# A change to a kernel

A Trainium2 kernel in raw Bass. Each change is traced through the code before it is run; then its result is given, and at the end why.

## The inputs

From the reference program:

~~~python
kernel_name = 'mk_decoder_postln_d2_seqx_r8_49f7e9'
~~~

The reference program's inputs, by name, type and shape:

~~~text
x: float32 [8, 56, 256]
ctx_2048: float32 [8, 1500, 256]
mask_BxS2_ik0: int32 [8, 1500]
L0_attn_Wq: float32 [256, 2048]
L0_attn_bq: float32 [2048]
L0_attn_Wk: float32 [256, 2048]
L0_attn_bk: float32 [2048]
L0_attn_Wv: float32 [256, 2048]
L0_attn_bv: float32 [2048]
L0_attn_Wo: float32 [2048, 256]
L0_attn_bo: float32 [256]
L0_xattn_Wq: float32 [256, 256]
L0_xattn_bq: float32 [256]
L0_xattn_Wkv: float32 [256, 512]
L0_xattn_bkv: float32 [512]
L0_xattn_Wp: float32 [256, 256]
L0_xattn_bp: float32 [256]
L0_ffn_w1: float32 [256, 256]
L0_ffn_w3: float32 [256, 256]
L0_ffn_w2: float32 [256, 256]
L0_ffn_wr: float32 [8, 256]
L1_attn_Wq: float32 [256, 256]
L1_attn_bq: float32 [256]
L1_attn_Wk: float32 [256, 256]
L1_attn_bk: float32 [256]
L1_attn_Wv: float32 [256, 256]
L1_attn_bv: float32 [256]
L1_attn_Wo: float32 [256, 256]
L1_attn_bo: float32 [256]
L1_xattn_Wq: float32 [256, 256]
L1_xattn_bq: float32 [256]
L1_xattn_Wk: float32 [256, 256]
L1_xattn_bk: float32 [256]
L1_xattn_Wv: float32 [256, 256]
L1_xattn_bv: float32 [256]
L1_xattn_Wo: float32 [256, 256]
L1_xattn_bo: float32 [256]
L1_xattn_ln_gamma: float32 [256]
L1_xattn_ln_beta: float32 [256]
L1_xattn_residual_scale: float32 []
L1_ffn_gate_weight: float32 [8, 256]
L1_ffn_gate_up_weights: float32 [8, 352, 256]
L1_ffn_down_weights: float32 [8, 256, 176]
L1_ffn_shared_gate_up: float32 [704, 256]
L1_ffn_shared_down: float32 [256, 352]
~~~

## The kernel

This version passes the check below. Parts that the changes do not touch are left out, as marked.

~~~python
from contextlib import ExitStack
import numpy as np
import concourse.bass as bass
from concourse import mybir
from concourse.alu_op_type import AluOpType as ALU
F32 = mybir.dt.float32
BF16 = mybir.dt.bfloat16
F16 = mybir.dt.float16
I16 = mybir.dt.int16
I32 = mybir.dt.int32
U32 = mybir.dt.uint32
ACT = mybir.ActivationFunctionType
AX = mybir.AxisListType
B, T, D, S = 8, 56, 256, 1500
TOKENS = B * T
TP = 2 * T
TT = TOKENS // TP
C2 = D // 128
KEYS = B * S
KP = 125
KT = KEYS // KP
H = 16
HD = D // H
DH0 = 128
EPS = 1e-5
LN255 = float(np.log(255.0))
MASKED = -1e30
E, F, FS = 8, 176, 352
UNIT = 2 * KP
V_STEP = 2
UNITS = KEYS // UNIT
PAIRS = H // 2
BLOCK = 500
BLOCKS = KEYS // BLOCK
TILES_PER_BLOCK = BLOCK // KP
LAG = 2
PRODUCT_LAG = 2
CUTS = 7
CHUNKS = 4
CHUNK = KEYS // CHUNKS
CHUNK_LOADS = 6
SPLIT_SCALE = 16.0
UNSCALE = 1.0 / (SPLIT_SCALE * SPLIT_SCALE)
ROUND_AT = 1024.0
# ... lines 45 to 50 stand in the diff
        self.held = []
    def sem(self, name):
        self.held.append(self.nc.alloc_semaphore(name))
        return self.held[-1]
    def renew_sems(self):
        with self.nc.Block() as block:
            @block.gpsimd
            def _(pool):
                for sem in self.held:
                    pool.sem_clear(sem)
        for sem in self.held:
            self.nc.release_semaphore(sem)
        self.held = []
    def sems(self, prefix, names):
        return {n: self.sem(f"{prefix}_{n}") for n in names.split()}
def linker(engine, sem, before=0):
    done = [before]
    def link(instruction):
        done[0] += 1
        instruction.then_inc(sem, 1)
        engine.wait_ge(sem, done[0])
    return link
def bcast(ap, shape):
    return ap.broadcast_to(shape)
NORM_SEMS = "var_ready std_ready x_ready xT_psum xT_ready"
def norm_vector(nc, dve, link, k, s, y):
    link(nc.vector.tensor_tensor(k.sum[:], y, k.res[:], ALU.add))
    for t in range(TT):
        last = nc.vector.bn_stats(k.stats[:, t, :], k.sum[:, t, :])
    link(last)
    for t in range(TT):
        last = nc.vector.bn_aggr(k.mv[:, t, :], k.stats[:, t, :])
    last.then_inc(s["var_ready"], 1)
    dve.wait_ge(s["std_ready"], 1)
    link(nc.vector.reciprocal(k.rstd[:], k.std[:]))
    for t in range(TT):
        last = nc.vector.tensor_scalar(k.x_tok[:, t, :], k.sum[:, t, :], k.mv[:, t, 0:1],
                                       k.rstd[:, t:t + 1], ALU.subtract, ALU.mult)
    last.then_inc(s["x_ready"], 1)
def norm_scalar(nc, act, k, s, xT_psum):
    act.wait_ge(s["var_ready"], 1)
    nc.scalar.activation(k.std[:], k.mv[:, :, 1], ACT.Sqrt, bias=EPS).then_inc(s["std_ready"], 1)
# ... lines 93 to 134 left out
def attention_vector(nc, dve, k, s, add_term, sc):
# ... lines 136 to 140 left out
    for g in range(GROUPS + 1):
# ... lines 142 to 150 left out
        if g >= 1:
# ... lines 152 to 156 left out
            nc.vector.tensor_tensor(k.prob[:, i % 2], k.expo[:, i % 2],
                                    bcast(k.row[:, i % 2, 8:12].unsqueeze(2), [TP, 4, TP]),
                                    ALU.mult).then_inc(s["p_ready"], 1)
def attention_scalar(nc, act, k, s, pt, o, place_output):
    for g in range(GROUPS + 3):
        if g < GROUPS:
# ... lines 163 to 165 left out
            for j in range(4):
                last = nc.scalar.activation(k.expo[:, g % 2, j], k.shift[:, g % 2, j], ACT.Exp,
                                            bias=k.row[:, g % 2, j:j + 1],
# ... lines 169 to 181 left out
def attention_buffers(nc, ctx, k):
    buffer = lambda name: ctx.enter_context(nc.sbuf_tensor(f"{name}_{k.phase}", [TP, 2, 4, TP], F32))
    k.shift, k.expo, k.prob, k.probT = buffer("shift"), buffer("expo"), buffer("prob"), buffer("probT")
    k.row = ctx.enter_context(nc.sbuf_tensor(f"row_{k.phase}", [TP, 2, 12], F32))
def layer0_attention(nc, k, d):
    k.phase = "a0"
    with ExitStack() as ctx:
# ... lines 189 to 203 left out
        ps = ctx.enter_context(nc.psum_tensor("a0_ps", [128, 8, 512], F32))
        s = k.sems("a0", "kv_w kv_bias kv_split kv_rows x wqk0 wqk1 wqk2 wqk3 wv wo bias qk_ready q_evac k_evac v_ready v_evac idm mask res y q_pair "
# ... lines 206 to 208 left out
        with nc.Block() as block:
            @block.sync
            def _(sp):
                sp.dma_start(k.x_T[:], d["x_T"].rearrange("(c p) n -> p c n", p=128)).then_inc(s["x"], 16)
                for i in range(4):
                    of = slice(i * 4 * DH0, (i + 1) * 4 * DH0)
                    for n, name in enumerate(("a0_Wq", "a0_Wk")):
                        sp.dma_start(w[:, n, :, of], d[name].rearrange("(c p) n -> p c n", p=128)[:, :, of])\
# ... lines 217 to 304 left out
            def _(act):
                act.dma_start(bqk[:], d["a0_bqk"]).then_inc(s["bias"], 16)
                act.dma_start(bv[:], d["a0_bv"].partition_broadcast(TP)).then_inc(s["bias"], 16)
                act.dma_start(bo[:], d["a0_bo"].partition_broadcast(TP)).then_inc(s["bias"], 16)
                act.dma_start(k.x_tok[:], d["x"].rearrange("(t p) n -> p t n", p=TP)).then_inc(s["bias"], 16)
                act.wait_ge(s["bias"], 64)
                for h in range(H):
                    act.wait_ge(s["qk_ready"], 2 * h + 1)
                    nc.scalar.activation(q_T[:, :, h], ps[:, 2 * (h % 2), 0:TOKENS], ACT.Identity,
                                         bias=bqk[:, 0, h:h + 1]).then_inc(s["q_evac"], 1)
                def place_output(g, bank):
                    h = 4 * (g % 4)
                    return nc.scalar.activation(
                        o_T[:, h:h + 4, (g // 4) * TP:(g // 4 + 1) * TP],
                        bank[:, 0:4 * TP].rearrange("p (j t) -> p j t", j=4), ACT.Copy)
                attention_scalar(nc, act, k, s, pt, o, place_output)
                norm_scalar(nc, act, k, s, ps[:, 0:2, 0:TOKENS])
            @block.vector
            def _(dve):
                link = linker(dve, s["res"])
                dve.wait_ge(s["bias"], 64)
                link(nc.vector.tensor_tensor(k.res[:], k.x_tok[:],
                                             bcast(bo[:].unsqueeze(1), [TP, TT, D]), ALU.add))
                for h in range(H):
                    dve.wait_ge(s["qk_ready"], 2 * h + 2)
                    nc.vector.tensor_scalar(k_T[:, h, :], ps[:, 2 * (h % 2) + 1, 0:TOKENS],
                                            bqk[:, 1, h:h + 1], None, ALU.add).then_inc(s["k_evac"], 1)
                for i in range(TT * 4):
                    t, n = i // 4, i % 4
                    dve.wait_ge(s["v_ready"], i + 1)
                    nc.vector.tensor_tensor(v[:, t, n * 512:(n + 1) * 512], ps[0:TP, 4 + i % 2, :],
                                            bv[:, n * 512:(n + 1) * 512], ALU.add).then_inc(s["v_evac"], 1)
                dve.wait_ge(s["mask"], 1)
                def add_term(g, out, scores):
                    return nc.vector.scalar_tensor_tensor(
                        out, scores[0:TP, 0:4 * TP].rearrange("p (j t) -> p j t", j=4), float(1.0 / np.sqrt(DH0)),
                        bcast(mask[:].unsqueeze(1), [TP, 4, TP]), ALU.mult, ALU.add)
                attention_vector(nc, dve, k, s, add_term, sc)
                dve.wait_ge(s["y"], 1)
                norm_vector(nc, dve, link, k, s, y)
def load_keys(sp, k, pair, chunk):
    at = slice(chunk * CHUNK, (chunk + 1) * CHUNK)
    for side in range(2):
        h = 2 * pair + side
        for j, part in enumerate(K_PARTS):
            if part is not None:
                row = 64 * side + 16 * j
                sp.dma_start(k.kx[row:row + 16, pair % 2, at], k.k_parts[part, h * HD:(h + 1) * HD, at])\
                    .then_inc(k.kx_loaded[pair % 2][chunk], 16)
TIMES = (PAIRS + 1) * BLOCKS + LAG
SIDE_FROM, SIDE_EARLY, SIDE_LATE = 4, 20, 6
SIDE_MID = 4 * (UNITS - SIDE_EARLY - SIDE_LATE)
SIDE_PLACES = ("pair", 0), ("one", 0), ("score", 3), ("one", 1)
ORDER = (("score", 0), ("score", 1), ("pair", 0), ("product", 0), ("one", 0), ("pair", 2), ("score", 2), ("score", 3),
         ("mixed", 0), ("product", 1), ("one", 1))
def second(T):
    return T - (BLOCKS + LAG)
def side_halves(T):
    mid, late = BLOCKS + LAG + 1, T - PAIRS * BLOCKS
    if SIDE_FROM <= T < SIDE_FROM + SIDE_EARLY:
        return [4 * (T - SIDE_FROM) + i for i in range(4)]
    if mid <= T < PAIRS * BLOCKS:
        return [4 * SIDE_EARLY + i for i in range(SIDE_MID)
                if T == mid + i * (PAIRS * BLOCKS - mid) // SIDE_MID]
    if 0 <= late < 4 * SIDE_LATE:
        return [4 * (UNITS - SIDE_LATE) + late]
    return []
def folded_pair(T):
    pair, at = divmod(second(T) - BLOCKS - 2, BLOCKS)
    return pair if at == 0 and 0 <= pair < PAIRS - 1 else None
def steps(T):
    scoring, again = T < PAIRS * BLOCKS, 0 <= second(T) < PAIRS * BLOCKS
    sides = side_halves(T)
    for what, i in ORDER:
        if what in ("pair", "one", "mixed") and scoring or what in ("score", "product") and again:
            yield what, i
        if (what, i) == ("pair", 0) and T % BLOCKS == 1 and 0 < T // BLOCKS <= PAIRS:
            yield "maxima", T // BLOCKS - 1
        if (what, i) in SIDE_PLACES and sides:
            yield "side", sides.pop(0)
    if folded_pair(T) is not None:
        yield "fold", folded_pair(T)
def ring_places():
    at, n = {}, 0
    for T in range(TIMES):
        for what, i in steps(T):
            if what in ("pair", "one", "mixed"):
                at[what, T, i] = n
                n += 2 if what == "pair" else 1
            elif what in ("maxima", "side", "fold"):
                at[what, i] = n
                n += 1
    at["fold", PAIRS - 1] = n
    return at
def layer0_cross_attention(nc, k, d):
    with ExitStack() as ctx:
        sb = lambda n, sh, dt=F32: ctx.enter_context(nc.sbuf_tensor(n, sh, dt))
        SLOTS = 6
# ... lines 403 to 405 left out
        kx = k.kx
# ... lines 407 to 437 left out
        ones_row = sb("c0_onesrow", [16, BLOCK], F16)
        top = sb("c0_top", [128, 2, 7, BLOCKS])
        row = sb("c0_row", [128, 3, 7])
        row_parts = sb("c0_rowparts", [128, 2, 7, 3], F16)
        offset = sb("c0_offset", [KP, TOKENS], F16)
        total = sb("c0_total", [KP, 32])
        fold = sb("c0_fold", [128, 2 * (HD + 1)])
        late = lambda np_, at, n: values[0:np_, KT * D // 2 + at:KT * D // 2 + at + n]
        expo = late(KP, 0, 5376).rearrange("p (s a n) -> p s a n", s=SLOTS, a=2)
        probs = late(KP, 5376, 2688).bitcast(F16).rearrange("p (s a n) -> p s a n", s=SLOTS, a=2)
        groups_out = late(128, 8064, 896).rearrange("p (s n) -> p s n", s=2)
        out = late(TP, 8960, 1088).rearrange("p (g t a e) -> p g t a e", g=PAIRS, t=TT, a=2)
        scaled = late(TP, 10048, 1024).rearrange("p (g t a e) -> p g t a e", g=PAIRS, t=TT, a=2)
        inv = late(TP, 11072, PAIRS * TT * 2)
        ctx_rows = late(TP, 11136, 1024).rearrange("p (t n) -> p t n", t=TT)
        ctx_T = late(128, 0, 896).rearrange("p (c n) -> p c n", c=C2)
        v_sums = parts[0:KP].rearrange("p s i c n -> p (s i c n)")[:, 0:6 * 2 * D]\
            .rearrange("p (g a n) -> p g a n", g=6, a=2)
        w = k.sum_all[:, 0:2 * D].rearrange("p (c n) -> p c n", c=C2)
        bias = k.sum_all[0:TP, 2 * D:3 * D]
        side_w = k.shared_w[:].rearrange("p (i c n) -> p i c n", i=2, c=C2)
        side_bk = sb("c0_sidebk", [128, C2])
        side_bv = k.shared_rows
        side_k = k_back_all[:, 0:4 * UNIT].rearrange("p (s c n) -> p s c n", s=2, c=C2)
        side_v = halves_all[0:KP, 0:4 * H * (HD + 1)].rearrange("p (s t h e) -> p s t h e", s=2, t=2, e=HD + 1)
        ps = ctx.enter_context(nc.psum_tensor("c0_ps", [128, 8, 512], F32))
        cs = k.sems("b0", "ones ones_row l0 l1 l2 kv k_max v_unit v_seen v_read k_scale k_inv k_int k_float k_back hi lo kT "
                   "placed stored vlink vzero v_reduced v_scale v_inv v_times v_int v_steps "
                   "q_load q q_link q_halves q_turned q_out q_stored")
        s = k.sems("c0", "side_w side_l0 side_l1 side_st0 side_st1 side_ones qx qx_zero q_mixed kx_ones w const "
                   "given taken rows link scored2 exp rounded vlink pv pv_sb tail ctx ctxT ctxT_sb y "
                   + NORM_SEMS)
        loaded = [cs["l0"], cs["l1"], cs["l2"]]
        ctx_src = d["ctx_T"].rearrange("(c p) n -> p c n", p=128)
        kd = k.k_parts
        turned = ps[:, 6:8, :].bitcast(F16).rearrange("p b (i c j n) -> p b i c j n", i=2, c=C2, j=2)
        q_ps = ps[0:TP, 6:8, :].rearrange("p b (t n) -> p (b t) n", n=D)
        q_turned = ps[:, 6:8, :].bitcast(F16)[:, :, 0:C2 * TOKENS].rearrange("p i (c n) -> p i c n", c=C2)
        side_loaded, side_stored = (s["side_l0"], s["side_l1"]), (s["side_st0"], s["side_st1"])
# ... lines 477 to 483 stand in the diff
                for u in range(IN_LOOP):
                    step(r, u)
                    if (r, u) in after:
                        after[r, u]()
            with engine.Fori(2, ROUNDS) as r:
                for u in range(IN_LOOP):
                    step(r, u)
            flush(ROUNDS)
        def behind(work, r, u, lag):
            if u >= lag:
                work(r, u - lag)
            elif not (isinstance(r, int) and r == 0):
                work(r - 1, u - lag + IN_LOOP)
        def wait_unit(engine, sem, r, u, lag=0, per_unit=1):
            if isinstance(r, int) and r * IN_LOOP + u < lag:
                return
            engine.wait_ge(sem, per_unit * (r * IN_LOOP + (u - lag + 1)))
        with nc.Block() as block:
            @block.sync
            def _(sp):
                def load_unit(m):
                    if m >= 2:
                        sp.wait_ge(s["taken"], place["side", 4 * (m - 2) + 3] + 1)
                    sp.dma_start(rows[:, m % 2], ctx_src[:, :, m * UNIT:(m + 1) * UNIT])\
                        .then_inc(side_loaded[m % 2], 16)
                def max_rows_of_ones(slot):
                    for side in range(2):
                        row = 64 * side + MAX_ROW
                        sp.dma_start(kx[row:row + 16, slot, :].rearrange("p (b n) -> p b n", n=BLOCK),
                                     bcast(ones_row[:].unsqueeze(1), [16, BLOCKS, BLOCK])).then_inc(s["kx_ones"], 16)
                def load(r, u):
                    wait_unit(sp, cs["kv"], r, u, 3)
                    sp.dma_start(rows[:, u % 3], ctx_src[:, :, bass.ds(r * (IN_LOOP * UNIT) + u * UNIT, UNIT)])\
                        .then_inc(loaded[u % 3], 16)
                def store(r, u):
                    if u % 2 == 0:
                        return
                    wait_unit(sp, cs["placed"], r, u)
                    if not (isinstance(r, int) and r == 0 and u == 1):
# ... lines 523 to 567 left out
                def load_projection():
                    sp.wait_ge(cs["v_times"], KT // V_STEP)
                    sp.dma_start(w, d["c0_Wp"].rearrange("(c p) n -> p c n", p=128)).then_inc(s["w"], 16)
                    sp.dma_start(bias, d["c0_bp"].partition_broadcast(TP)).then_inc(s["w"], 16)
                for T in range(TIMES):
                    for part in side_halves(T):
# ... lines 574 to 576 left out
                        sp.wait_ge(s["taken"], place["side", part] + 1)
# ... lines 578 to 596 left out
            def _(pool):
                nc.gpsimd.memset(ones_row[:], 1.0 / UNSCALE).then_inc(cs["ones_row"], 1)
# ... lines 599 to 604 left out
                        bcast(k_scale[:, u % 3, :].rearrange("p (j h) -> p j h", j=2).unsqueeze(3),
                              [KP, 2, H, HD]), ALU.mult).then_inc(cs["k_back"], 1)
                def low(r, u):
                    wait_unit(pool, cs["hi"], r, u)
                    nc.gpsimd.tensor_tensor(halves[:, u % 3, 1], k_back[:, u % 3], halves[:, u % 3, 0],
                                            ALU.subtract).then_inc(cs["lo"], 1)
                def step(r, u):
                    behind(scale_back, r, u, 1)
                    behind(low, r, u, 1)
                def flush(r):
                    behind(scale_back, r, 0, 1)
                    behind(low, r, 0, 1)
                rounds(pool, step, flush)
                for i in range(4):
                    pool.wait_ge(s["const"], i + 1)
                    of = slice((i % 2) * wide, (i % 2 + 1) * wide)
                    nc.gpsimd.affine_select(out=fold[:, of], in_=fold[:, of], compare_op=ALU.not_equal, fill=1.0,
                                            base=-32 * i, pattern=[[-1, wide]], channel_multiplier=1)\
                        .then_inc(s["const"], 1)
                pool.wait_ge(s["const"], 5)
                pool.wait_ge(cs["v_seen"], UNITS)
                nc.gpsimd.partition_all_reduce(v_reduced, v_max, KP, bass.bass_isa.ReduceOp.absmax)\
                    .then_inc(cs["v_reduced"], 1)
                pool.wait_ge(cs["v_inv"], 1)
                link = linker(pool, s["vlink"])
                def sum_values(group):
                    pool.wait_ge(cs["v_steps"], 8 * group + 8)
                    if group == 0:
                        pool.wait_ge(cs["stored"], (UNITS // 2) * 32)
                    tiles = v_steps[:, 16 * group:16 * group + 16, :].rearrange("p (j a) n -> p j a n", a=2)
                    link(nc.gpsimd.tensor_tensor(v_sums[:, group], tiles[:, 0], tiles[:, 1], ALU.add))
                    for j in range(2, 8):
                        link(nc.gpsimd.tensor_tensor(v_sums[:, group], v_sums[:, group], tiles[:, j], ALU.add))
                for i in range(KT // V_STEP):
                    at = v_rows[:, i * V_STEP:(i + 1) * V_STEP, :]
                    nc.gpsimd.tensor_tensor(at, at, bcast(v_inv.unsqueeze(1), [KP, V_STEP, D]), ALU.mult)\
                        .then_inc(cs["v_times"], 1)
                    pool.wait_ge(cs["v_times"], i + 1)
                    if i % 8 == 3 and i > 8:
# ... lines 644 to 650 stand in the diff
            def _(pe):
                pe.wait_ge(cs["ones"], 1)
                def project(r, u):
                    pe.wait_ge(loaded[u % 3], r * 32 + (u // 3 + 1) * 16)
                    wait_unit(pe, cs["k_int"], r, u, 3)
                    wait_unit(pe, cs["v_read"], r, u, 3)
                    for kv in range(2):
                        of = slice(kv * D, (kv + 1) * D)
                        bank = ps[0:KP, 2 * (u % 3) + kv, :]
                        nc.tensor.matmul(bank.rearrange("p (j n) -> p j n", j=2), ones[:],
                                         bcast(bias_rows[:, of].unsqueeze(1), [KP, 2, D]),
                                         start=True, stop=False, skip_group_check=True)
                        for j in range(2):
                            for c in range(C2):
                                last = nc.tensor.matmul(bank[:, j * D:(j + 1) * D],
                                                        rows[:, u % 3, c, j * KP:(j + 1) * KP],
                                                        kv_w[:, c, of], start=False, stop=(c == C2 - 1),
                                                        skip_group_check=True)
                    last.then_inc(cs["kv"], 1)
                def turn(r, u):
                    wait_unit(pe, cs["lo"], r, u)
                    wait_unit(pe, cs["placed"], r, u, 2)
                    for i in range(2):
                        for c in range(C2):
                            for j in range(2):
                                last = nc.tensor.transpose(turned[:, u % 2, i, c, j, 0:KP],
                                                           halves[:, u % 3, i, j, c * 128:(c + 1) * 128],
                                                           k.ident_h[0:KP, 0:KP])
                    last.then_inc(cs["kT"], 1)
                def step(r, u):
                    project(r, u)
                    behind(turn, r, u, 3)
                def query():
                    pe.wait_ge(cs["q_load"], 32)
                    for t in range(TT):
                        for c in range(C2):
                            last = nc.tensor.matmul(q_ps[:, t, :], k.x_T[:, c, t * TP:(t + 1) * TP], q_w[:, c, :],
                                                    start=(c == 0), stop=(c == C2 - 1))
                    last.then_inc(cs["q"], 1)
                def turn_queries():
                    for i in range(2):
                        pe.wait_ge(cs["q_halves"], i + 1)
                        for c in range(C2):
                            for t in range(TT):
                                last = nc.tensor.transpose(q_turned[:, i, c, t * TP:(t + 1) * TP],
                                                           q_halves[:, i, t, c * 128:(c + 1) * 128],
                                                           k.ident_h[0:TP, 0:TP])
                        last.then_inc(cs["q_turned"], 1)
# ... lines 699 to 706 stand in the diff
                        pe.wait_ge(k.kx_loaded[pair % 2][at // (BLOCKS // CHUNKS)],
                                   (pair // 2 + 1) * 16 * CHUNK_LOADS)
                def first(T, t, a, n):
                    pair, at = divmod(T, BLOCKS)
                    of, q0 = slice(64 * a, 64 * a + 64), 64 * a + t * 128
                    nc.tensor.matmul(ring(n)[:, 0:BLOCK], qx[of, pair, q0:q0 + 128],
                                     kx[of, pair % 2, at * BLOCK:(at + 1) * BLOCK],
                                     start=True, stop=True).then_inc(s["given"], 1)
                def both_heads(T, t):
                    n = place["pair", T, t]
                    ring_free(n + 1)
                    first(T, t, 0, n)
                    first(T, t, 1, n + 1)
                def one_head(T, a):
                    n = place["one", T, a]
                    ring_free(n)
                    first(T, 1, a, n)
                def mixed(T):
                    pair, at = divmod(T, BLOCKS)
                    n = place["mixed", T, 0]
                    ring_free(n)
                    nc.tensor.matmul(ring(n)[:, 0:BLOCK], q_mixed[:, pair, :],
                                     kx[:, pair % 2, at * BLOCK:(at + 1) * BLOCK],
                                     start=True, stop=True).then_inc(s["given"], 1)
                def maxima(pair):
                    n = place["maxima", pair]
                    pe.wait_ge(s["rows"], pair + 1)
                    ring_free(n)
                    for t in range(3):
                        nc.tensor.matmul(ring(n)[MAX_ROW:MAX_ROW + 3, t * 128:(t + 1) * 128],
                                         row_parts[:, pair % 2, t, :], k.ident_h[:], start=True, stop=True)
                        nc.tensor.matmul(ring(n)[64 + MAX_ROW:64 + MAX_ROW + 3, 64 + t * 128:64 + (t + 1) * 128],
                                         row_parts[:, pair % 2, 4 + t, :], k.ident_h[:], start=True, stop=True)
                    nc.tensor.matmul(ring(n)[MAX_ROW:MAX_ROW + 3, 384:448], row_parts[:, pair % 2, 3, :],
                                     k.ident_h[:, 0:64], start=True, stop=True)
                    nc.tensor.matmul(ring(n)[64 + MAX_ROW:64 + MAX_ROW + 3, 0:64], row_parts[:, pair % 2, 3, :],
                                     k.ident_h[:, 64:128], start=True, stop=True).then_inc(s["given"], 1)
                def side(part):
                    n = place["side", part]
                    m, kind, half = part // 4, part // 2 % 2, part % 2
                    a = m % 2
                    if part == 0:
                        pe.wait_ge(s["side_w"], 64)
                    if part % 4 == 0:
                        pe.wait_ge(side_loaded[a], (m // 2 + 1) * 16)
                    ring_free(n)
                    for c in range(C2):
                        if kind == 0:
                            last = nc.tensor.matmul(ring(n)[:, 0:UNIT],
                                                    side_w[:, 0, c, half * 128:(half + 1) * 128],
                                                    rows[:, a, c, :], start=(c == 0), stop=(c == C2 - 1))
                        else:
                            last = nc.tensor.matmul(ring(n)[0:KP, 0:D],
                                                    rows[:, a, c, half * KP:(half + 1) * KP],
                                                    side_w[:, 1, c, :], start=(c == 0), stop=(c == C2 - 1))
                    last.then_inc(s["given"], 1)
                def score(n):
                    pair, tile = divmod(n, KT)
# ... lines 765 to 775 stand in the diff
                    pair, at = divmod(b, KT // 2)
                    pe.wait_ge(s["rounded"], 2 * b + 2)
                    if at == 0 and pair > 0:
                        pe.wait_ge(s["pv_sb"], pair)
                    for g in range(4):
                        n = 2 * b + g // 2
                        nc.tensor.matmul(ps[32 * g:32 * g + 32, 3, 0:TOKENS], total[:],
                                         expo[:, n % SLOTS, g % 2, :], start=(at == 0), stop=False,
                                         skip_group_check=True)
                    for g in range(4):
                        n, h = 2 * b + g // 2, 2 * pair + g % 2
                        last = nc.tensor.matmul(ps[32 * g:32 * g + HD, 3, 0:TOKENS],
                                                v_steps[:, n % KT, h * HD:(h + 1) * HD],
                                                probs[:, n % SLOTS, g % 2, :], start=False, stop=True,
                                                skip_group_check=True)
                    if at % 8 == 7:
                        if b == 7:
                            pe.wait_ge(s["vlink"], 7 * (KT // 16))
                        for g in range(4):
                            h = 2 * pair + g % 2
                            last = nc.tensor.matmul(ps[32 * g:32 * g + HD, 3, 0:TOKENS],
                                                    v_sums[:, at // 8, g // 2, h * HD:(h + 1) * HD], offset[:],
                                                    start=False, stop=True, skip_group_check=True)
                    last.then_inc(s["pv"], 1)
                def fold_groups(pair):
                    n = place["fold", pair]
                    pe.wait_ge(s["pv_sb"], pair + 1)
                    ring_free(n)
                    for t in range(TT):
                        last = nc.tensor.matmul(ring(n)[0:TP, t * 2 * wide:(t + 1) * 2 * wide],
                                                groups_out[:, pair % 2, t * TP:(t + 1) * TP], fold[:],
                                                start=True, stop=True)
                    last.then_inc(s["given"], 1)
                pe.wait_ge(s["qx"], 16 * 6)
                pe.wait_ge(s["qx_zero"], 4)
                pe.wait_ge(s["kx_ones"], 32)
                pe.wait_ge(cs["k_int"], UNITS)
                pe.wait_ge(cs["v_read"], UNITS)
                pe.wait_ge(s["q_mixed"], 2)
                for T in range(TIMES):
# ... lines 816 to 822 left out
                    for what, i in steps(T):
                        if what == "pair":
                            both_heads(T, i)
                        elif what == "one":
# ... lines 827 to 833 left out
                        elif what == "score":
                            score(n + i)
                        elif what == "product" and n // 2 + i >= PRODUCT_LAG:
                            product(n // 2 + i - PRODUCT_LAG)
# ... lines 838 to 841 left out
                for b in range(PAIRS * KT // 2 - PRODUCT_LAG, PAIRS * KT // 2):
                    product(b)
# ... lines 844 to 855 left out
            def _(dve):
# ... lines 857 to 923 left out
                def highest(n, pair, tile, at):
                    dve.wait_ge(s["given"], n + 1)
                    nc.vector.tensor_reduce(top[:, pair % 2, tile, at:at + 1], ring(n)[:, 0:BLOCK], AX.X, ALU.max)\
                        .then_inc(s["taken"], 1)
                def last_maximum(pair):
                    T = (pair + 1) * BLOCKS - 1
                    return max(place["mixed", T, 0], place["one", T, 1])
                def cut_maxima(pair, step):
# ... lines 932 to 935 left out
                    elif step == 1:
                        last = nc.vector.tensor_scalar(row[:, 0, :], row[:, 1, :], -UNSCALE, None, ALU.mult)
# ... lines 938 to 944 left out
                def place_maxima(pair):
                    n = place["maxima", pair]
                    dve.wait_ge(s["given"], n + 1)
                    for a in range(2):
                        at = slice(64 * a + MAX_ROW, 64 * a + MAX_ROW + 3)
                        last = nc.vector.tensor_copy(qx[at, pair, :], ring(n)[at, 0:TOKENS])
                    last.then_inc(s["taken"], 1)
# ... lines 952 to 963 left out
                def take_side(part):
# ... lines 965 to 972 left out
                    if kind == 0:
                        last = nc.vector.tensor_scalar(side_k[:, a, half, :], ring(n)[:, 0:UNIT],
                                                       side_bk[:, half:half + 1], None, ALU.add)
                    else:
                        last = nc.vector.tensor_tensor(
                            side_v[:, a, half, :, 0:HD], ring(n)[0:KP, 0:D].rearrange("p (h e) -> p h e", e=HD),
                            side_bv[:].rearrange("p (h e) -> p h e", e=HD), ALU.add)
                    last.then_inc(s["taken"], 1)
                def take_fold(pair):
                    n = place["fold", pair]
                    dve.wait_ge(s["given"], n + 1)
                    nc.vector.tensor_copy(out[:, pair].rearrange("p t a e -> p (t a e)"),
                                          ring(n)[0:TP, 0:TT * 2 * wide]).then_inc(s["taken"], 1)
                for T in range(TIMES):
# ... lines 987 to 990 left out
                    for what, i in steps(T):
# ... lines 992 to 994 left out
                        elif what == "one":
                            highest(place["one", T, i], pair, 1 + 4 * i, at)
# ... lines 997 to 1004 left out
                        if at == 0 and T > 0 and what in ("pair", "one", "mixed"):
                            if cut == 0:
                                dve.wait_ge(s["taken"], last_maximum(pair - 1) + 1)
# ... lines 1008 to 1010 left out
                    if T == PAIRS * BLOCKS:
                        dve.wait_ge(s["taken"], last_maximum(PAIRS - 1) + 1)
# ... lines 1013 to 1015 left out
                dve.wait_ge(s["taken"], place["fold", PAIRS - 1] + 1)
                link = linker(dve, s["tail"])
                dve.wait_ge(s["w"], 32)
                link(nc.vector.tensor_tensor(k.res[:], k.x_tok[:], bcast(bias.unsqueeze(1), [TP, TT, D]),
# ... lines 1020 to 1032 left out
            def _(act):
# ... lines 1034 to 1050 left out
                    if u % 2 == 0 and not (isinstance(r, int) and r == 0):
                        act.wait_ge(cs["stored"], (3 * r + (u // 2) - 2) * 32)
                    nc.scalar.activation(
                        parts[:, slot, :, :, at].rearrange("p i c (j n) -> p (i c) j n", j=2),
                        turned[:, u % 2, :, :, :, 0:KP].rearrange("p i c j n -> p (i c) j n"),
                        ACT.Copy).then_inc(cs["placed"], 1)
                def step(r, u):
                    keep_v(r, u)
                    behind(to_float, r, u, 1)
                    behind(place_keys, r, u, 3)
                    behind(high, r, u, 1)
                def flush(r):
                    for u in range(3):
                        if u == 0:
                            behind(to_float, r, u, 1)
                        behind(place_keys, r, u, 3)
                        if u == 0:
                            behind(high, r, u, 1)
                def take_queries():
                    for i in range(2):
                        act.wait_ge(cs["q_turned"], i + 1)
                        nc.scalar.activation(q_halves_T[:, i], q_turned[:, i], ACT.Copy).then_inc(cs["q_out"], 1)
                rounds(act, step, flush, {(0, 2): take_queries})
                for i in range(KT // V_STEP):
                    act.wait_ge(cs["v_times"], i + 1)
                    if i >= 2:
                        act.wait_ge(cs["v_steps"], i - 1)
                    nc.scalar.activation(v_int[:, i % 2], v_rows[:, i * V_STEP:(i + 1) * V_STEP, :], ACT.Copy)\
                        .then_inc(cs["v_int"], 1)
                    act.wait_ge(cs["v_int"], i + 1)
                    nc.scalar.activation(v_steps[:, i * V_STEP:(i + 1) * V_STEP, :], v_int[:, i % 2], ACT.Copy)\
                        .then_inc(cs["v_steps"], 1)
                act.wait_ge(cs["v_steps"], KT // V_STEP)
                def take_groups(pair):
                    act.wait_ge(s["pv"], (pair + 1) * (KT // 2))
                    if pair >= 2:
                        act.wait_ge(s["taken"], place["fold", pair - 2] + 1)
                    nc.scalar.activation(groups_out[:, pair % 2, :], pv, ACT.Copy).then_inc(s["pv_sb"], 1)
                for n in range(PAIRS * KT):
# ... lines 1090 to 1097 stand in the diff
                act.wait_ge(s["ctxT"], 1)
                nc.scalar.activation(ctx_T, ps[:, 0:2, 0:TOKENS], ACT.Copy).then_inc(s["ctxT_sb"], 1)
                norm_scalar(nc, act, k, s, ps[:, 4:6, 0:TOKENS])
def route_shift(nc, link, k, logits, shifted):
    r = k.route
    link(nc.vector.tensor_reduce(r[:, :, 24], logits, AX.X, ALU.max, negate=True))
    nc.vector.tensor_tensor(r[:, :, 0:8], logits, bcast(r[:, :, 24:25], [TP, TT, E]), ALU.add)\
        .then_inc(shifted, 1)
def route_choose(nc, link, k, gates, normalise, chosen):
    r = k.route
    link(nc.vector.tensor_reduce(r[:, :, 25], r[:, :, 8:16], AX.X, ALU.add))
    link(nc.vector.reciprocal(r[:, :, 26], r[:, :, 25]))
    link(nc.vector.tensor_tensor(r[:, :, 0:8], r[:, :, 8:16], bcast(r[:, :, 26:27], [TP, TT, E]), ALU.mult))
    for t in range(TT):
        last = nc.vector.max(r[:, t, 16:24], r[:, t, 0:8])
    link(last)
    for t in range(TT):
        last = nc.vector.max_index(k.route_at[:, t, :], r[:, t, 16:24], r[:, t, 0:8])
    link(last)
    link(nc.vector.tensor_copy(k.route_idx[:], k.route_at[:]))
    if normalise:
        link(nc.vector.tensor_tensor(r[:, :, 27], r[:, :, 16], r[:, :, 17], ALU.add))
        link(nc.vector.reciprocal(r[:, :, 28], r[:, :, 27]))
        link(nc.vector.tensor_tensor(r[:, :, 16:18], r[:, :, 16:18], bcast(r[:, :, 28:29], [TP, TT, 2]),
                                     ALU.mult))
    for i in range(2):
        to = (r[:, :, 8:16], gates)[i]
        link(nc.vector.tensor_tensor(r[:, :, 29:37], bcast(k.expert[:].unsqueeze(1), [TP, TT, E]),
                                     bcast(k.route_idx[:, :, i:i + 1], [TP, TT, E]), ALU.is_equal))
        link(nc.vector.tensor_tensor(to, r[:, :, 29:37], bcast(r[:, :, 16 + i:17 + i], [TP, TT, E]), ALU.mult))
    nc.vector.tensor_tensor(gates, gates, r[:, :, 8:16], ALU.add).then_inc(chosen, 1)
def layer0_mlp(nc, k, d):
    with ExitStack() as ctx:
        sb = lambda n, sh, dt=F32: ctx.enter_context(nc.sbuf_tensor(n, sh, dt))
        w = sb("f0_w", [128, 3, C2, D])
        wr = sb("f0_wr", [128, C2, E])
        h1 = sb("f0_h1", [128, C2, TOKENS])
        h2 = sb("f0_h2", [TP, TT, D])
        gates = sb("f0_gates", [TP, TT, E])
        mixed = sb("f0_mixed", [128, C2, E])
        y_sb = sb("f0_y", [TP, TT, D])
        ps = ctx.enter_context(nc.psum_tensor("f0_ps", [128, 8, 512], F32))
        s = k.sems("f0", "w layer1 logits shifted exp gates h1 h1_sb h2 h2_sb mixed mixed_sb y link zero iota " + NORM_SEMS)
        logits = ps[0:TP, 0, 0:TT * E].rearrange("p (t e) -> p t e", e=E)
        h2_ps = ps[0:TP, 3:5, :].rearrange("p b (t n) -> p (b t) n", n=D)
        with nc.Block() as block:
# ... lines 1144 to 1189 left out
            def _(act):
                act.wait_ge(s["shifted"], 1)
                nc.scalar.activation(k.route[:, :, 8:16], k.route[:, :, 0:8], ACT.Exp).then_inc(s["exp"], 1)
# ... lines 1193 to 1198 left out
            def _(dve):
# ... lines 1200 to 1205 left out
                dve.wait_ge(s["exp"], 1)
# ... lines 1207 to 1213 left out
def layer1_attention(nc, k, d):
    k.phase = "a1"
    with ExitStack() as ctx:
# ... lines 1217 to 1228 left out
        ps = ctx.enter_context(nc.psum_tensor("a1_ps", [128, 8, 512], F32))
# ... lines 1230 to 1235 left out
        with nc.Block() as block:
# ... lines 1237 to 1294 left out
            def _(act):
                act.wait_ge(s["qk"], 1)
                for c in range(C2):
                    nc.scalar.activation(q_T[:, c, :], ps[:, c, 0:TOKENS], ACT.Identity,
                                         bias=bqk[:, 0, c:c + 1]).then_inc(s["q_sb"], 1)
# ... lines 1300 to 1335 left out
def mask_heads(nc, k, q_heads, q_T):
    for h in range(8):
        last = nc.scalar.activation(q_heads[:, 1, h, :], q_T[:, 1, :], ACT.Copy, scale=k.head_mask[:, h:h + 1])
    return last
def layer1_cross_attention(nc, k, d):
    with ExitStack() as ctx:
# ... lines 1342 to 1352 left out
        sums = sb("c1_sums", [T, 4, H])
# ... lines 1354 to 1356 left out
        ps = ctx.enter_context(nc.psum_tensor("c1_ps", [128, 8, 512], F32))
        s = k.sems("c1", "experts l0 l1 q q_sb q_heads zero attend scored "
                   "clip exp pv link acc_sb turned rows merged ctx_out y rs var2 std2 " + NORM_SEMS)
        loaded = [s["l0"], s["l1"]]
        y = ps[0:TP, 0:2, :].rearrange("p b (t n) -> p (b t) n", n=D)
        def sequences(engine, tile, later=(), at_end=()):
# ... lines 1363 to 1386 left out
        with nc.Block() as block:
# ... lines 1388 to 1403 left out
            def _(pe):
# ... lines 1405 to 1410 left out
                def product(b, parity, i):
                    n = b * TILES + i
                    since(pe, s["exp"], n, 0)
# ... lines 1414 to 1423 left out
                def tile(b, parity, i):
# ... lines 1425 to 1430 left out
                    for c in range(C2):
                        for a in range(2):
                            of, heads = slice(64 * a, 64 * a + 64), slice(4 * a, 4 * a + 4)
                            last = nc.tensor.matmul(
                                ps[0:KP, 2 + 2 * (i % 2) + a, c * 4 * T:(c + 1) * 4 * T].rearrange(
                                    "p (h t) -> p h t", h=4),
                                k_T[of, parity, c, i * KP:(i + 1) * KP], q_heads[of, c, heads, bass.ds(b * T, T)],
                                start=True, stop=True)
                    last.then_inc(s["scored"], 1)
                    if n >= 2:
                        product(*before(n - 2))
# ... lines 1442 to 1455 left out
                sequences(pe, tile, ((4, turn), (7, merge)), (lambda: product(*before(KT - 2)),
                                                              lambda: product(*before(KT - 1))))
# ... lines 1458 to 1465 left out
            def _(act):
                act.wait_ge(s["q"], 1)
                act.wait_ge(s["rs"], 1)
                for c in range(C2):
                    nc.scalar.activation(q_T[:, c, :], ps[:, 2 + c, 0:TOKENS], ACT.Identity, scale=0.25,
                                         bias=bqk[:, 0, c:c + 1]).then_inc(s["q_sb"], 1)
# ... lines 1472 to 1474 left out
                def tile(b, parity, i):
# ... lines 1476 to 1479 left out
                    nc.scalar.activation(probs[:, i % 3], clipped[:, i % 2], ACT.Exp,
                                         scale=attend[:, 0, at], bias=attend[:, 1, at]).then_inc(s["exp"], 1)
# ... lines 1482 to 1488 left out
                nc.scalar.activation(k.std[:], k.mv[:, :, 1], ACT.Sqrt, bias=EPS).then_inc(s["std2"], 1)
                norm_scalar(nc, act, k, s, ps[:, 2:4, 0:TOKENS])
            @block.vector
            def _(dve):
# ... lines 1493 to 1503 left out
                def tile(b, parity, i):
                    n = b * TILES + i
                    since(dve, s["scored"], n, 0)
                    since(dve, s["exp"], n, 2)
# ... lines 1508 to 1558 left out
EC = E * F // 128
# ... lines 1560 to 1598 left out
        at = (n - EC) * 128
        sp.dma_start(wd[0:size(n), n, :], d["f1_Sd"][at:at + size(n), :]).then_inc(loaded, 16)
EXPERT_LOADS = 6 + SC
def layer1_experts(nc, k, d):
    with ExitStack() as ctx:
# ... lines 1604 to 1611 left out
        ps = ctx.enter_context(nc.psum_tensor("f1_ps", [128, 8, 512], F32))
        s = k.sems("f1", "logits shifted exp gates gT gT_sb sel select up silu mid inner down link "
# ... lines 1614 to 1616 left out
        with nc.Block() as block:
# ... lines 1618 to 1632 left out
            def _(pe):
# ... lines 1634 to 1638 left out
                def up(n):
# ... lines 1640 to 1643 left out
                    of = sgu if n >= EC else wgu
                    at = (n - EC if n >= EC else n) * 128
                    for i in range(2):
                        for c in range(C2):
                            last = nc.tensor.matmul(ps[0:size(n), 2 * i + n % 2, 0:TOKENS],
                                                    of[:, i, c, at:at + size(n)], k.x_T[:, c, :],
# ... lines 1650 to 1675 left out
            def _(act):
                act.wait_ge(s["shifted"], 1)
                nc.scalar.activation(k.route[:, :, 8:16], k.route[:, :, 0:8], ACT.Exp).then_inc(s["exp"], 1)
# ... lines 1679 to 1687 left out
                nc.scalar.activation(k.std[:], k.mv[:, :, 1], ACT.Sqrt, bias=EPS).then_inc(s["std_ready"], 1)
            @block.vector
            def _(dve):
# ... lines 1691 to 1694 left out
                dve.wait_ge(s["exp"], 1)
# ... lines 1696 to 1712 left out
def program(nc, k, d, phases=99):
# ... lines 1714 to 1743 left out
    with ExitStack() as cross, ExitStack() as own:
        for n, sublayer in enumerate(sublayers[:phases]):
            if n == 1:
                k.v_scale = cross.enter_context(nc.sbuf_tensor("v_scale", [KP, D], F32))
                k.kx = cross.enter_context(nc.sbuf_tensor("kx", [128, 2, KEYS], F16))
                k.kx_floats = k.kx[:, 1, :].bitcast(F32)
# ... lines 1750 to 1803 left out
~~~

## The check

Each version is built for the chip and then run in the instruction-level simulator with its race detector on. The run must end, and the outputs must be finite and agree with the reference within bounds. A version can fail by a data race, a semaphore race, a deadlock, NaN or inf, wrong values, a read of memory that it has not written, or a refusal by the build. The simulator fills memory that was never written with NaN and refuses most reads of bytes that still belong to an earlier tile.

## Change 1, to the kernel above

~~~diff
--- before.py
+++ after.py
@@ -45,6 +45,7 @@
 K_PARTS = (0, 1, None, 0)
 Q_PARTS = (0, 0, None, 1)
 MAX_ROW = 32
+RING, SCORES = (0, 1, 2, 5), (4, 6, 7)
 class Core:
     def __init__(self, nc, ctx):
         self.nc, self.ctx = nc, ctx
@@ -477,7 +478,8 @@
         y = ps[0:TP, 2:4, :].rearrange("p b (t n) -> p (b t) n", n=D)
         pv = ps[:, 3, 0:TOKENS]
         place = ring_places()
-        ring = lambda n: ps[:, n % 3, :]
+        ring = lambda n: ps[:, RING[n % len(RING)], :]
+        score_bank = lambda i: ps[0:KP, SCORES[i % len(SCORES)], 0:TOKENS]
         wide = HD + 1
         def rounds(engine, step, flush=lambda r: None, after={}):
             for r in range(2):
@@ -644,7 +646,7 @@
                         sum_values(i // 8 - 1)
                 sum_values(KT // 16 - 1)
                 for n in range(PAIRS * KT):
-                    pool.wait_ge(s["exp"], n + 1)
+                    pool.wait_ge(s["exp"], 2 * n + 2)
                     nc.gpsimd.tensor_scalar(probs[:, n % SLOTS], expo[:, n % SLOTS], ROUND_AT, 1.0,
                                             ALU.add, ALU.mult).then_inc(s["rounded"], 1)
             @block.tensor
@@ -699,8 +701,8 @@
                     pe.wait_ge(cs["q_out"], 2)
                 rounds(pe, step, after={(0, 0): query, (0, 2): turn_queries})
                 def ring_free(n):
-                    if n >= 3:
-                        pe.wait_ge(s["taken"], n - 2)
+                    if n >= len(RING):
+                        pe.wait_ge(s["taken"], n - len(RING) + 1)
                 def keys_loaded(T):
                     pair, at = divmod(T, BLOCKS)
                     if at % (BLOCKS // CHUNKS) == 0:
@@ -765,11 +767,11 @@
                     if tile == 0:
                         pe.wait_ge(s["taken"], place["maxima", pair] + 1)
                     if n >= 2:
-                        pe.wait_ge(s["exp"], n - 1)
+                        pe.wait_ge(s["exp"], 2 * n + 2 - len(SCORES))
                     keys = slice(tile * KP, (tile + 1) * KP)
                     for a in range(2):
                         of = slice(64 * a, 64 * a + 64)
-                        last = nc.tensor.matmul(ps[0:KP, 4 + 2 * (n % 2) + a, 0:TOKENS], kx[of, pair % 2, keys],
+                        last = nc.tensor.matmul(score_bank(2 * n + a), kx[of, pair % 2, keys],
                                                 qx[of, pair, :], start=True, stop=True)
                     last.then_inc(s["scored2"], 1)
                 def product(b):
@@ -1090,8 +1092,9 @@
                     act.wait_ge(s["scored2"], n + 1)
                     if n >= SLOTS:
                         act.wait_ge(s["pv"], (n - SLOTS) // 2 + 1)
-                    nc.scalar.activation(expo[:, n % SLOTS], ps[0:KP, 4 + 2 * (n % 2):6 + 2 * (n % 2), 0:TOKENS],
-                                         ACT.Exp, scale=UNSCALE, bias=LN255).then_inc(s["exp"], 1)
+                    for a in range(2):
+                        nc.scalar.activation(expo[:, n % SLOTS, a], score_bank(2 * n + a), ACT.Exp,
+                                             scale=UNSCALE, bias=LN255).then_inc(s["exp"], 1)
                     if n % KT == 3 and n > KT:
                         take_groups(n // KT - 1)
                 take_groups(PAIRS - 1)
~~~

### Trace

1. The hunks, in order.
   - Constants: `RING = (0, 1, 2, 5)`, `SCORES = (4, 6, 7)`.
   - `ring(n)` goes from `n % 3` to four banks. New `score_bank(i)` is a [125, 448] fp32 view cycling through banks 4, 6, 7.
   - Pool: `pool.wait_ge(s["exp"], 2 * n + 2)`.
   - `ring_free`: guard `n >= 4`, wait on `taken` for `n - 3`.
   - `score(n)`: wait on `exp` for `2 * n + 2 - len(SCORES)`, that is `2n - 1`, still under `if n >= 2`. The two matmuls go to `score_bank(2n)` and `score_bank(2n + 1)`.
   - Activation: one Exp per head instead of one per pair of banks, each raising `exp` by 1.

2. Bank map. `pv = ps[:, 3, 0:TOKENS]` keeps bank 3, and `product` writes `ps[..., 3, 0:TOKENS]`. Ring {0, 1, 2, 5}, scores {4, 6, 7} and pv {3} are disjoint and cover all eight banks. A score output is 448 fp32 = 1792 bytes, inside one 2 KiB bank.

3. Ring reuse. Place n sits in `RING[n % 4]`; its previous occupant is n-4. The wait `taken >= n - 3` means places 0 to n-4 are taken, if DVE takes them in place order as `ring_places` numbers them. n=4: wait 1, place 0 is out. n=5: wait 2. `both_heads` calls `ring_free(n + 1)` for two places, which covers the smaller n too. n=3 uses bank 5 for the first time and needs no ring wait. The count is exact.

4. Is bank 5 free at its first ring use? `project` wrote `2 * (u % 3) + kv`, so banks 0 to 5, and before the T loop PE executes `pe.wait_ge(cs["k_int"], UNITS)` and `pe.wait_ge(cs["v_read"], UNITS)`. Those are the same two waits that `project` uses before it rewrites its banks, so bank 5 is released with banks 0 to 2.

5. Are banks 6 and 7 free of `turned` when score 0 now writes bank 6? `keys_loaded` waits on `kx_loaded`, whose data come from `k.k_parts`. The stores of those parts wait on `cs["placed"]`, and `place_keys` is the reader of `turned`. Part of the SP chain is left out, including the load side. The old code already used 6 and 7 at n=1, immediately after n=0, with no wait between them, so the change moves the first access only by one tile in the same PE run.

6. Exp numbering. Activation tile n, head a, is the (2n + a + 1)-th increment of `exp`. Pool at n=0 waits 2: both heads of tile 0. At n=1 it waits 4. At the last tile, n = 8·96 - 1 = 767, it waits 1536 = 2·768. The increments all come from ACT, whose queue is strict FIFO by the Trainium skill's PSUM page, and the value 2n+2 needs every earlier increment, so it is also sound by count alone.

7. `expo` slots. ACT writes `expo[:, n % 6, a]` after `act.wait_ge(s["pv"], (n - SLOTS) // 2 + 1)` for n >= 6, placed before both Exps. `product` reads `expo` and `probs` after `rounded >= 2b + 2`, and Pool reaches that only after both heads. Closed.

8. Operand legality. `expo[:, n % SLOTS, a]` is [125, 448] fp32 in SBUF and `score_bank` is [125, 448] fp32 in PSUM. ScalarE may read PSUM, and `scale` and `bias` are unchanged. Two Exps write different halves of the slot.

9. Score bank reuse, middle trip. Tile n writes score numbers 2n and 2n+1. Their previous occupants are 2n-3 and 2n-2. Release of number 2n-2 is `exp >= 2n - 1`.
   - n=2: numbers 4 and 5, banks 6 and 7, previous numbers 1 and 2; wait 3. Number 2 is the third Exp. Correct.
   - n=3: numbers 6 and 7, banks 4 and 6, previous 3 and 4; wait 5. Correct.
   - n=767: numbers 1534 and 1535, previous 1531 and 1532; wait 1533. Correct.

10. First trips. n=0: numbers 0 and 1 go to banks 4 and 6. n=1: number 2 goes to `SCORES[2]` = 7, number 3 goes to `SCORES[3 % 3]` = bank 4. Bank 4 holds number 0, the first head of tile 0, which ACT reads. The formula would ask for `2 * 1 + 2 - 3 = 1`, but `if n >= 2:` skips the wait at n=1. With the old four banks, tile 1 had fresh banks 6 and 7, so the guard was right then.

11. Does another wait order tile 1 behind the first Exp? `ORDER` begins `("score", 0), ("score", 1)`, and `steps` yields nothing between them: "maxima" follows ("pair", 0), and "side" follows only members of `SIDE_PLACES`, which holds ("score", 3). At T = BLOCKS + LAG = 26, `second(T)` is 0, so `score(0)` and `score(1)` are adjacent. In `score`, `if tile == 0` waits on `taken` for tile 0 only, and `taken` is raised by DVE, not ACT. So PE issues tile 0 (banks 4, 6, `scored2` = 1) and then tile 1 (banks 7, 4) with no wait on ACT.

12. The other side: ACT waits `scored2 >= 1`, then reads bank 4 for number 0. Number 3's matmul has `start=True` and overwrites the same partitions and columns of bank 4. Nothing orders that read before this write. The Trainium skill states that a TensorE write and a ScalarE read of one bank and quadrant must be kept apart, and that the hardware does not arbitrate.

13. Does it deadlock anywhere? Every `exp` wait names a count that ACT reaches from earlier scores: tile n needs 2n-1 Exps, which belong to tiles up to n-1. No cycle appears there. Tail banks, `y` in 2 and 3 and the norm in 4 and 5, follow DVE's wait for the last `fold` taken; part of that PE code is left out.

14. Ranking. The unguarded reuse of bank 4 by tile 1 exists on every schedule at the start of pair 0, before any value is compared. If PE wins, tile 0 head 0 would also hold tile 1's scores, but the unordered pair itself comes first. The forecast is a data race between the PE write of `score_bank(3)` and the ACT read of `score_bank(0)`.

Verdict before the run: it fails with a data race (chance of passing: 4 in 100).

### Result

The version failed with a data race.

~~~text
PsumBankConflict: PSUM bank conflict (core 0): PE WRITE(c0_ps) and the earlier PE WRITE(c0_ps) both use PSUM bank 4, partitions 0-31, and nothing orders them: the earlier instruction is PE instruction #1599 and engine PE is only synchronized with PE instructions through #1594. PSUM collision: two Tensor Engine matmuls from different row tiles (stationary operands at SBUF partitions 0 and 64, tiling mode 64x128) write the same PSUM bank quadrant (partitions 0-124 and 0-124) without ordering. The PE array runs different row tiles of one tiling mode concurrently; on trn2 this is NRT error 1004 (PSUM_COLLISION) at 4 or more fp32 columns per matmul and silently wrong sums at 1-2 columns.
Prior Instruction I-4723 :  PE Matmult wait:S[c0_taken]>=258 out=[dt.float32@c0_ps_set+2048:[[4096, 125], [1, 448]]] in=[dt.float16@c0_qx_set:[[3584, 64], [1, 448]], dt.float16@kx_set:[[24000, 64], [1, 125]]] start_tensor_calc=True stop_tensor_calc=True tile_size=(64, 128) tile_position=(0, 0) 
Current Instruction I-4726 :  PE Matmult out=[dt.float32@c0_ps_set+2048:[[4096, 125], [1, 448]]] in=[dt.float16@c0_qx_set+229376:[[3584, 64], [1, 448]], dt.float16@kx_set+1536125:[[24000, 64], [1, 125]]] start_tensor_calc=True stop_tensor_calc=True tile_size=(64, 128) tile_position=(64, 0)  update:S[c0_scored2]++1
~~~

## Trying a fix

Step 10 found the skipped guard. I-4723 is tile 0's row-0 matmul, I-4726 tile 1's row-64 matmul, both on bank 4 (`+2048`). The checker met this PE pair before step 12's read. Tile 1 needs `exp >= 1`, which follows `scored2 >= 1` and thus orders both hazards.

~~~diff
--- before.py
+++ after.py
@@ -767,5 +767,5 @@
                     if tile == 0:
                         pe.wait_ge(s["taken"], place["maxima", pair] + 1)
-                    if n >= 2:
+                    if n >= 1:
                         pe.wait_ge(s["exp"], 2 * n + 2 - len(SCORES))
                     keys = slice(tile * KP, (tile + 1) * KP)
~~~

At n=1 the wait is `exp >= 1`: tile 0's first Exp has read bank 4, after `scored2` reported both tile 0 matmuls. Later tiles already wait for 2n-1. The new wait needs only tile 0, so no cycle is visible; later `pv` counts also suffice, tile 4k needing 2k-2 products before `score(4k+1)`. What remains is a fault in left-out code, such as a bank hand-over, that this early failure could have hidden. Chance of passing: 90 in 100.

The patched version passed the check.

The run confirms that `if n >= 1:` closes the fault; the patched version was not run on a chip. The patch is a cure and keeps the ring of four banks, the three score banks and the split Exps. It gives up some overlap: tile 1's two matmuls can no longer go ahead of tile 0's first Exp. Later tiles wait as before. Of the two, only the second, number 3, needs the wait, since number 2 goes to bank 7, which no earlier score has used. No run tested a hunk alone.

## Why change 1 failed

The deciding rule, in the message and the Trainium skill's PSUM page, is that queue order does not separate different row tiles of one tiling mode in one bank quadrant. Before the change, `4 + 2 * (n % 2) + a` gave tile 1 fresh banks and kept each bank on one row tile.

A chip would likely be harmed: ACT's read of bank 4 was unordered with tile 1's write, a collision that page reports as an error with wrong data. Whether the two matmuls really overlap, with two others between them, is not run.

The trace in hindsight. The forecast of a failure by a data race was right. Steps 10 and 11 decided it.

Step 14 is false in "a data race between the PE write of `score_bank(3)` and the ACT read of `score_bank(0)`" as the reported conflict: the checker met two PE writes from different row tiles first.

The ACT read of step 12 is a real hazard by the code but unreported; the patched version orders it with the same wait. The passing run leaves steps 3 to 9 without an objection in the simulator. Steps 5 and 13 rested partly on left-out lines.

To carry over. When a bank rotation shrinks, recompute the first trip that reuses a bank and the guard on its wait; where matmuls of different row tiles of one tiling mode come to share a bank quadrant, as an odd count of banks makes the two heads at partitions 0 and 64 do here, also check what orders each write after the other row tile's write to that bank, because TensorE queue order does not separate such row tiles.
